# A change to a kernel

A Trainium2 kernel in raw Bass for eight cores. Each change is traced through the code before it is run; then its result is given, and at the end why.

## The inputs

From the reference program:

~~~python
kernel_name = 'mk_sandwich_d2_jaxref_1024_06e271'
~~~

The reference program's inputs, by name, type and shape, before any split over the cores:

~~~text
L0_attn_x: float32 [8, 2048, 1024]
L0_attn_W_qkv: float32 [1024, 3072]
L0_attn_b_qkv: float32 [3072]
L0_attn_W_vconv: float32 [1024, 3]
L0_ffn_W1: float32 [4096, 1024]
L0_ffn_b1: float32 [4096]
L0_ffn_W2: float32 [1024, 4096]
L0_ffn_b2: float32 [1024]
L1_attn_basis: float32 [1024, 256]
L1_attn_q_coeffs: float32 [256, 256]
L1_attn_k_coeffs: float32 [256, 256]
L1_attn_v_coeffs: float32 [256, 256]
L1_attn_o_coeffs: float32 [256, 256]
L1_attn_decay_logit: float32 []
L1_attn_out_scale: float32 []
L1_ffn_ln1_w: float32 [1024]
L1_ffn_ln1_b: float32 [1024]
L1_ffn_ln2_w: float32 [1024]
L1_ffn_ln2_b: float32 [1024]
L1_ffn_smha_sim: float32 [1024, 8]
L1_ffn_smha_gates: float32 [8]
L1_ffn_q_proj: float32 [8, 1024, 128]
L1_ffn_k_proj: float32 [8, 1024, 128]
L1_ffn_v_proj: float32 [8, 1024, 128]
L1_ffn_o_proj: float32 [8, 128, 1024]
L1_ffn_moe_sim: float32 [1024, 8]
L1_ffn_moe_gates: float32 [8]
L1_ffn_w1: float32 [8, 1024, 1024]
L1_ffn_w2: float32 [8, 1024, 1024]
~~~

## The kernel

This version passes the check below. Parts that the changes do not touch are left out, as marked.

~~~python
import numpy as np
from contextlib import ExitStack
import concourse.bass as bass
import concourse.mybir as mybir
from concourse.bass_utils import run_bass_kernel_spmd
F32 = mybir.dt.float32
BF16 = mybir.dt.bfloat16
AF = mybir.ActivationFunctionType
ALU = mybir.AluOpType
AX = mybir.AxisListType
T = 2048
D = 1024
NT = T // 128
ND = D // 128
EPS = 1e-5
# ... lines 16 to 20 left out
WS = REG5 + 32768
# ... lines 22 to 57 left out
    def link(self, ins):
        self.n += 1
        ins.then_inc(self.sem, 1)
        self.eng.wait_ge(self.sem, self.n)
def build():
# ... lines 63 to 75 left out
    def ps(scope, name, shape, dtype):
        return scope.enter_context(nc.psum_tensor(name, shape, dtype))
    idbf = sb("idbf", [128, 128], BF16)
# ... lines 79 to 90 left out
    mhalf = sb("mhalf", [128, 16], F32)
    bst = sb("bst", [128, 4 * 12], F32)
    mvY, mvA, mvO, mvX, mvH, mvF = [sb("mv" + c, [128, 32], F32) for c in "YAOXHF"]
    rY, rA, rO, rX, r14, rH, rF = [sb("rs" + c, [128, 16], F32) for c in ("Y", "A", "O", "X", "N", "H", "F")]
    nmY, nmA, nmO, nm14, nmH, nmF = [sb("nm" + c, [128, 16], F32) for c in ("Y", "A", "O", "N", "H", "F")]
    pt4 = sb("pt4", [128, 16], F32)
# ... lines 97 to 166 left out
    tmd = [at("tmd%d" % k, [128, D], BF16, REG3 + 24576 + 2048 * k) for k in range(2)]
# ... lines 168 to 173 left out
    rfm = [at("rfm%d" % k, [128, 256], BF16, WS + 10240 + 512 * k) for k in range(4)]
# ... lines 175 to 192 left out
    with ExitStack() as z:
        ps_tr = [ps(z, "ps_tr%d" % k, [128, 1024], BF16) for k in range(2)]
        ps_qkv = [ps(z, "ps_qkv%d" % k, [128, 512], F32) for k in range(3)]
        ps_ct = [ps(z, "ps_ct%d" % k, [128, 1024], BF16) for k in range(2)]
        ps_k = ps(z, "ps_k", [128, 64], F32)
    with ExitStack() as z:
        ps_s = ps(z, "ps_s", [128, 2048], F32)
        with ExitStack() as y:
            ps_at = ps(y, "ps_at", [128, 1024], BF16)
        with ExitStack() as y:
            ps_b0 = ps(y, "ps_b0", [128, 512], F32)
            ps_o = ps(y, "ps_o", [128, 1024], F32)
            ps_n2 = ps(y, "ps_n2", [128, 1024], BF16)
    with ExitStack() as z:
        ps_h = [ps(z, "ps_h%d" % k, [128, 512], F32) for k in range(4)]
        ps_y = [ps(z, "ps_y%d" % k, [128, 512], F32) for k in range(3)]
        with ExitStack() as y:
            ps_w = ps(y, "ps_w", [128, 1024], BF16)
        with ExitStack() as y:
            ps_wf = ps(y, "ps_wf", [128, 512], F32)
# ... lines 213 to 221 stand in the diff
                ps_sbf = ps(x, "ps_sbf", [128, 512], F32)
            with ExitStack() as x:
                ps_sab = ps(x, "ps_sab", [128, 1024], BF16)
                ps_sbb = ps(x, "ps_sbb", [128, 1024], BF16)
# ... lines 226 to 230 left out
        ps_ng = ps_sbf[:, 256:392]
    with ExitStack() as z:
        ps_S = ps(z, "ps_S", [128, 2048], F32)
        ps_T = ps(z, "ps_T", [128, 1024], BF16)
        ps_om = ps(z, "ps_om", [128, 1024], F32)
        ps_ag = ps(z, "ps_ag", [128, 512], F32)
    with ExitStack() as z:
        ps_i5 = [ps(z, "ps_i5%s" % nm, [128, 1024], F32) for nm in "ab"]
        ps_m5 = [ps(z, "ps_m5%d" % k, [128, 512], F32) for k in range(4)]
# ... lines 240 to 262 left out
    s_yvar, s_yr, s_x2y = [sem(n) for n in ("y_var", "y_rstd", "x2_made")]
# ... lines 264 to 270 left out
    s_pft, s_pfe, s_dh, s_hu, s_hb, s_q1, s_q1e, s_qd = [
        sem(n) for n in ("pf_transposed", "pf_ready", "state_psum", "state_updated", "state_ready", "q_psum",
                         "q_ready", "q_decayed")]
    s_st, s_ste, s_rr, s_re, s_lo, s_m4, s_r4, s_x3, s_x3st = [
        sem(n) for n in ("st_psum", "st_ready", "r_psum", "r_ready", "l1out_psum", "l1out_stats", "l1out_rstd",
                         "x3_made", "x3_stored")]
    s_m5, s_r5, s_ap5, s_t5, s_e5, s_ng, s_nge, s_gr, s_gx, s_gy, s_rw = [
        sem(n) for n in ("x3_stats", "n1_rstd", "n1_applied", "n1_transposed", "n1_ready", "gate_psum",
# ... lines 279 to 301 left out
    def tile_view(tl, fc, half):
        return bass.AP(tl, half * 8 * D + fc * 128, [[NT * D, 128], [D, 8], [1, 128]])
    def fm_view(tl, i):
        return bass.AP(tl, i * 128, [[ND * T, 128], [T, ND], [1, 128]])
# ... lines 306 to 313 left out
    def grid4(tl, base):
        return bass.AP(tl, 32 * base, [[128, 128], [8, 4], [1, 8]])
    def tiles4(tl, base):
        return bass.AP(tl, 4 * base, [[16, 128], [1, 4], [0, 8]])
    def experts4(tl, mi):
# ... lines 319 to 324 stand in the diff
        return bass.AP(tl, 8 * base + 1, [[32, 128], [2, 4]])
    def xrow(i):
        return X2[:, i * D:(i + 1) * D]
    def wt_dst(j):
        c, r = j // 8, j % 8
        if r < 4:
            return bass.AP(w1c[c % 2], r * 128, [[4096, 128], [512, 8], [1, 128]])
        return bass.AP(w2c[c % 2], (r - 4) * 256, [[4096, 128], [128, 2], [1024, 4], [1, 128]])
    def wt_src(j):
        if j % 8 < 4:
            return ps_w[:]
        return bass.AP(ps_w, 0, [[1024, 128], [512, 2], [128, 4], [1, 128]])
    def tensor_program(t):
        t.wait_ge(s_gid, 1)
        t.wait_ge(s_vconst, 1)
        def n_transposes(i):
# ... lines 341 to 343 left out
            for c in range(ND):
                ins = t.transpose(ps_tr[i % 2][:, c * 128:(c + 1) * 128], n0t[i % 2][:, c * 128:(c + 1) * 128], idbf[:])
# ... lines 346 to 357 left out
        def conv_transposes(fc, q):
# ... lines 359 to 364 left out
            for j in range(8):
                ins = t.transpose(ps_ct[c % 2][:, j * 128:(j + 1) * 128],
                                  src[:, (q % 2) * 1024 + j * 128:(q % 2) * 1024 + (j + 1) * 128], idbf[:])
# ... lines 368 to 402 left out
        def scores(i):
# ... lines 404 to 412 left out
            t.matmul(ps_s[:, W - 128:W], idbf[:], mneg[:], start=False, stop=True).then_inc(s_sps, 1)
# ... lines 414 to 466 left out
        def l1_setup(k):
# ... lines 468 to 481 left out
            else:
                c, half = (k - 6) // 2, k % 2
# ... lines 484 to 507 left out
        def ffn_outer(n):
# ... lines 509 to 514 left out
            for u in range(4):
                for half in range(2):
                    k = 8 * n + 2 * u + half
                    if k >= 3:
                        t.wait_ge(s_yadd, k - 2)
                    for ic in range(4):
                        ins = t.matmul(ps_y[k % 3][:], hf[n % 2][:, ic * 512 + u * 128:ic * 512 + (u + 1) * 128],
                                       w2c[c % 2][:, ic * 1024 + half * 512:ic * 1024 + (half + 1) * 512],
# ... lines 523 to 531 left out
        def proj_unit(k):
            p, e = k // 8, k % 8
            if e == 0:
                t.wait_ge(s_e5, p + 1)
            if k == 0:
                t.wait_ge(s_wq[0], 240)
            if k == 5:
                t.wait_ge(s_wq[1], 144)
            if k >= 2:
                t.wait_ge(s_pja, k - 1)
            for cc in range(ND):
                ins = t.matmul(ps_pj[k % 2][:], n1b[p // 4 % 2][:, cc * 512 + (p % 4) * 128:cc * 512 + (p % 4 + 1) * 128],
                               wqkv[:, e * 3072 + cc * 384:e * 3072 + (cc + 1) * 384],
                               start=(cc == 0), stop=(cc == ND - 1))
            ins.then_inc(s_pj, 1)
            if e == 1 and p > 0:
                qk_transposes(p - 1)
        def qk_transposes(p):
# ... lines 550 to 555 left out
            elif s4 < 4 and p % 4 == 0:
                t.wait_ge(s_pfe, 4 * s4 + 4)
            elif s4 < 4 and p % 4 == 1:
                t.wait_ge(s_ste, 4 * s4 + 4)
            for x in range(2):
                ins = t.transpose(ps_qk[:, x * 128:(x + 1) * 128], qk_tm[p % 2][:, x * 128:(x + 1) * 128], idbf[:])
            ins.then_inc(s_qkt, 1)
# ... lines 563 to 570 stand in the diff
                ins = t.transpose(ps_t[p % 2][:, c * 128:(c + 1) * 128], tmc[p % 2][:, c * 128:(c + 1) * 128], idbf[:])
            ins.then_inc(s_t3, 1)
        def p_matmuls(p):
            t.wait_ge(s_e3, p + 1)
            if p == 0:
                t.wait_ge(s_yadd, 256)
            if p % 4 > 0:
                t.wait_ge(s_pe, p)
            elif p > 0:
                t.wait_ge(s_re, p)
            for c in range(ND):
                ins = t.matmul(ps_pr, n3t[p % 2][:, c * 128:(c + 1) * 128], basis_b[:, c * 256:(c + 1) * 256],
                               start=(c == 0), stop=(c == ND - 1))
            ins.then_inc(s_p, 1)
# ... lines 585 to 595 stand in the diff
                t.matmul(dst[:, 0:128], tok(cc), tok(cc), start=(cc == 0), stop=(cc == ND - 1))
            for cc in range(ND):
                ins = t.matmul(dst[:, 128:136], tok(cc), sim_b[mi][:, cc * 8:(cc + 1) * 8],
                               start=(cc == 0), stop=(cc == ND - 1))
            ins.then_inc(s_ng, 1)
        def n1_gate(p):
            t.wait_ge(s_e5, p + 1)
            if p % 4 > 0:
                t.wait_ge(s_nge, p)
            elif p > 0:
                t.wait_ge(s_qke, p - 1)
            else:
# ... lines 608 to 628 stand in the diff
                if u > 0:
                    t.wait_ge(s_pfe, p)
                elif s4 > 0:
                    t.wait_ge(s_nge, p0)
                    if s4 > 1:
                        t.wait_ge(s_qke, 4 * (s4 - 1))
                for x in range(2):
# ... lines 636 to 642 stand in the diff
                    break
                t.wait_ge(s_pd, p + 1)
                if u < 2:
                    t.wait_ge(s_e3, p0 + 4)
                else:
                    t.wait_ge(s_hu, p - 1)
# ... lines 649 to 652 left out
            for u in range(4):
# ... lines 654 to 659 left out
                for x in range(2):
                    for c in range(2):
                        ins = t.matmul(ps_q1[:, x * 128:(x + 1) * 128], Amat[:, c * 256 + x * 128:c * 256 + (x + 1) * 128],
# ... lines 663 to 669 stand in the diff
                if u > 0:
                    t.wait_ge(s_ste, p)
                elif s4 > 0:
                    t.wait_ge(s_qke, 4 * (s4 - 1) + 1)
                else:
                    t.wait_ge(s_pfe, 4)
                for c in range(2):
                    ins = t.matmul(ps_st, pf[u][:, c * 128:(c + 1) * 128], q1[u][:, c * 128:(c + 1) * 128],
# ... lines 678 to 684 stand in the diff
                t.wait_ge(s_qd, p + 1)
                t.wait_ge(s_hb, p + 1)
                if u > 0:
# ... lines 688 to 690 left out
                for x in range(2):
                    t.matmul(ps_pr[:, x * 128:(x + 1) * 128], p_tm[u][:, x * 128:(x + 1) * 128], STm[u][:],
                             start=True, stop=False)
                    for c in range(2):
                        ins = t.matmul(ps_pr[:, x * 128:(x + 1) * 128], Hb[p % 4][:, c * 256 + x * 128:c * 256 + (x + 1) * 128],
# ... lines 696 to 726 stand in the diff
        def pt_block(i, bg):
            n = cgrp[i] + bg
            j0, j1 = bg * 8, min(i + 1, bg * 8 + 8)
            if bg == 0:
# ... lines 731 to 733 left out
                elif i >= 2:
# ... lines 735 to 737 left out
            for j in range(j0, j1):
                ins = t.transpose(ps_T[:, (j - j0) * 128:(j - j0 + 1) * 128], P2[i % 2][:, j * 128:(j + 1) * 128], idbf[:])
            ins.then_inc(s_ptt, 1)
        def o_proj(i, half):
            if half == 0:
# ... lines 743 to 747 left out
            for e in range(8):
                ins = t.matmul(ps_om[:, half * 512:(half + 1) * 512], afm[i % 2][:, e * 128:(e + 1) * 128],
                               op_b[:, e * 1024 + half * 512:e * 1024 + (half + 1) * 512],
# ... lines 751 to 754 left out
        for it in range(NT + 5):
            if it < NT:
# ... lines 757 to 765 left out
                ins = t.matmul(ps_S[:, W - 128:W], idbf[:], mneg[:], start=False, stop=True)
# ... lines 767 to 787 left out
            if 0 <= i < NT:
# ... lines 789 to 792 left out
                for e in range(8):
                    ins = t.transpose(ps_T[:, e * 128:(e + 1) * 128], asc[i % 2][:, e * 128:(e + 1) * 128], idbf[:])
# ... lines 795 to 851 left out
    def vector_program(v):
        ch = Chain(v, s_dvc)
        nbs = [0]
        def half_stats(src, u):
            for half in range(2):
                ins = v.bn_stats(bst[:, 12 * u + 6 * half:12 * u + 6 * half + 6], src[:, half * 512:(half + 1) * 512])
            ins.then_inc(s_bs, 1)
            nbs[0] += 1
            v.wait_ge(s_bs, nbs[0])
# ... lines 861 to 863 left out
        for i in range(NT + 3):
            if i < NT:
# ... lines 866 to 868 left out
                v.bn_aggr(mvH[:, 2 * i:2 * i + 2], bst[:, 12 * (i % 4):12 * (i % 4) + 12]).then_inc(s_m1, 1)
# ... lines 870 to 874 left out
        for fc in range(ND):
# ... lines 876 to 883 left out
            v.scalar_tensor_tensor(cfm[:, 0:T - 1], vc[:, 1:T], wv_pp[:, fc * 3 + 2:fc * 3 + 3],
                                   cfm[:, 0:T - 1], ALU.mult, ALU.add).then_inc(s_cb, 1)
# ... lines 886 to 892 left out
            if fc == 0:
                v.wait_ge(s_kl, 160)
                v.wait_ge(s_kc, 1)
                for mi in range(2):
                    ch.link(v.tensor_mul(simsq[:], sim_b[mi][:], sim_b[mi][:]))
                    v.tensor_reduce(rn_pp[:, 8 * mi:8 * mi + 8], bass.AP(simsq, 0, [[64, 128], [1, 8], [8, 8]]),
                                    AX.X, ALU.add).then_inc(s_kd, 1)
# ... lines 900 to 917 left out
        def tau_sums():
            v.wait_ge(s_abs, 64)
            v.tensor_reduce(sm[:, 9:10], asums[:, 0:32], AX.X, ALU.add)
            v.tensor_reduce(sm[:, 10:11], asums[:, 32:64], AX.X, ALU.add).then_inc(s_tau, 1)
# ... lines 922 to 930 left out
        for it in range(NT + 2):
            i = it - 2
            if i >= 0:
                v.wait_ge(s_o, i + 1)
                v.scalar_tensor_tensor(o_sb[i % 2][:], D_tm[:, i * D:(i + 1) * D], npii[:, i:i + 1], ps_o[:],
                                       ALU.mult, ALU.add).then_inc(s_oev, 1)
                v.wait_ge(s_oev, i + 1)
                half_stats(o_sb[i % 2], i % 4)
                v.bn_aggr(mvA[:, 2 * i:2 * i + 2], bst[:, 12 * (i % 4):12 * (i % 4) + 12]).then_inc(s_mt, 1)
# ... lines 940 to 944 left out
            if i >= 0:
                v.wait_ge(s_rt, i + 1)
                v.wait_ge(s_xl[i % 4], 16 * (i // 4 + 1))
                v.scalar_tensor_tensor(xin[i % 4][:], o_sb[i % 2][:], rA[:, i:i + 1], xin[i % 4][:],
                                       ALU.mult, ALU.add).then_inc(s_x1m, 1)
                v.wait_ge(s_x1m, i + 1)
                half_stats(xin[i % 4], i % 4)
                v.bn_aggr(mvF[:, 2 * i:2 * i + 2], bst[:, 12 * (i % 4):12 * (i % 4) + 12]).then_inc(s_m2, 1)
            i = it - 1
            if 0 <= i < NT:
# ... lines 955 to 957 left out
                ch.link(v.tensor_reduce(npii[:, i:i + 1], dscr[:], AX.X, ALU.add))
            if it == NT:
                tau_sums()
        def ternary(j):
# ... lines 962 to 969 left out
            v.scalar_tensor_tensor(wtb[j % 2][:], twa, taus[:, 2 * m:2 * m + 1], thr[:],
                                   ALU.is_gt, ALU.add).then_inc(s_wt, 1)
        for j in range(8):
            ternary(j)
        def y_stats(x):
            i = y_order[x]
            if x >= 2:
                v.wait_ge(s_x2y, x - 1)
            half_stats(xrow(i), x % 2)
            v.bn_aggr(mvY[:, 2 * i:2 * i + 2], bst[:, 12 * (x % 2):12 * (x % 2) + 12]).then_inc(s_yvar, 1)
        def x2_make(x):
            i = y_order[x]
            v.wait_ge(s_yr, x + 1)
            v.wait_ge(s_xr[x % 2], 16 * (x // 2 + 1))
            v.scalar_tensor_tensor(xrow(i), xrow(i), rY[:, i:i + 1], xr[x % 2][:],
                                   ALU.mult, ALU.add).then_inc(s_x2y, 1)
        def n3_stats(p):
            half_stats(xrow(15 - p), p % 4)
            v.bn_aggr(mvA[:, 2 * p:2 * p + 2], bst[:, 12 * (p % 4):12 * (p % 4) + 12]).then_inc(s_m3, 1)
        def n3_evict(p):
            v.wait_ge(s_t3, p + 1)
            if p >= 2:
                v.wait_ge(s_p, p - 1)
            v.tensor_copy(n3t[p % 2][:], ps_t[p % 2][:]).then_inc(s_e3, 1)
        v.wait_ge(s_rows, 32)
        for n in range(32):
# ... lines 996 to 999 left out
            if n == 31:
                x2_make(11)
                v.wait_ge(s_x2y, 4)
            for u in range(4):
                i = g_ * 4 + u
                for half in range(2):
                    k = 8 * n + 2 * u + half
                    dd = X2[:, i * D + half * 512:i * D + (half + 1) * 512]
                    v.wait_ge(s_y, k + 1)
                    if c == 0:
                        v.tensor_add(dd, ps_y[k % 3][:], b2_bc[:, half * 512:(half + 1) * 512]).then_inc(s_yadd, 1)
                    else:
                        v.wait_ge(s_yadd, 8 * (4 * c - 4 + g_) + 2 * u + half + 1)
                        v.tensor_add(dd, dd, ps_y[k % 3][:]).then_inc(s_yadd, 1)
                x = 4 * (n - 28) + u
                if 28 <= n < 31:
                    v.wait_ge(s_yadd, 8 * n + 2 * u + 2)
                    y_stats(x)
                    if x > 0:
                        x2_make(x - 1)
                elif n == 31:
                    n3_stats(u)
        v.wait_ge(s_yadd, 256)
        y_stats(12)
        y_stats(13)
# ... lines 1025 to 1035 stand in the diff
            a, w = acc[p % 2], rw1_tm[:, p * 8 + e:p * 8 + e + 1]
            if e == 0:
                v.wait_ge(s_rw, p // 4 + 1)
            v.wait_ge(s_pj, k + 1)
            if k > 0:
                v.wait_ge(s_pja, k)
            if e == 0:
                v.tensor_scalar(a[:], ps_pj[k % 2][:], w, None, ALU.mult).then_inc(s_pja, 1)
            elif e < 7:
                v.scalar_tensor_tensor(a[:], ps_pj[k % 2][:], w, a[:], ALU.mult, ALU.add).then_inc(s_pja, 1)
            else:
                if p >= 2:
                    v.wait_ge(s_qkt, p - 1)
                v.scalar_tensor_tensor(qk_tm[p % 2][:], ps_pj[k % 2][:, 0:256], w, a[:, 0:256], ALU.mult, ALU.add)
                v.scalar_tensor_tensor(v_tm[:, i * 128:(i + 1) * 128], ps_pj[k % 2][:, 256:384], w, a[:, 256:384],
                                       ALU.mult, ALU.add).then_inc(s_pja, 1)
            if e == 1 and p > 0:
                qk_evict(p - 1)
# ... lines 1054 to 1058 left out
        def gate_evict(n, src, col):
            v.wait_ge(s_ng, n + 1)
            ch.link(v.tensor_mul(dscr[:], src[:, 0:128], idf32[:]))
            v.tensor_copy(lgall[:, col * 8:(col + 1) * 8], src[:, 128:136])
            v.tensor_reduce(glst[:, col:col + 1], dscr[:], AX.X, ALU.add).then_inc(s_nge, 1)
            v.wait_ge(s_nge, n + 1)
        def gating(mi, base, rw):
            n = 4 * mi + base
            sl = slice(32 * base, 32 * base + 32)
# ... lines 1068 to 1074 left out
            v.tensor_scalar(act16[:, 4 * base:4 * base + 4], bass.AP(t8a, 32 * base, [[128, 128], [8, 4]]),
# ... lines 1076 to 1083 left out
            ch.link(v.tensor_mul(t8a[:, sl], t8a[:, sl], mka[:, sl]))
            ch.link(v.tensor_reduce(act16[:, 4 * base:4 * base + 4], grid4(t8a, base), AX.X, ALU.add))
            ch.link(v.reciprocal(act16[:, 4 * base:4 * base + 4], act16[:, 4 * base:4 * base + 4]))
# ... lines 1087 to 1111 stand in the diff
                if p >= 4:
# ... lines 1113 to 1119 stand in the diff
                    break
                v.wait_ge(s_dh, p + 1)
                v.wait_ge(s_hb, p + 1)
                v.scalar_tensor_tensor(Hf[:], Hf[:], kpow[:, 257:258], ps_dh[u % 2][:], ALU.mult,
# ... lines 1124 to 1130 stand in the diff
                if p >= 4:
# ... lines 1132 to 1163 stand in the diff
            if it < NT:
                v.wait_ge(s_sp, it + 1)
                v.reduce_max(smx[:, it:it + 1], ps_S[:, 0:128 * (it + 1)], AX.X, negate=True).then_inc(s_mx, 1)
# ... lines 1167 to 1179 left out
            if 0 <= i < NT:
                v.wait_ge(s_om, 2 * i + 2)
                v.scalar_tensor_tensor(xrow(i), xrow(i), rX[:, 15 - i:16 - i], ps_om[:], ALU.mult,
                                       ALU.add).then_inc(s_hs, 1)
                v.wait_ge(s_hs, i + 1)
                half_stats(xrow(i), i % 4)
                v.bn_aggr(mvH[:, 2 * i:2 * i + 2], bst[:, 12 * (i % 4):12 * (i % 4) + 12]).then_inc(s_m7, 1)
            i = it - 1
            if 0 <= i < NT:
# ... lines 1189 to 1191 left out
                v.tensor_tensor(asc[i % 2][:].rearrange("p (e h) -> p e h", e=8),
                                bass.AP(ps_ag, 0, [[512, 128], [0, 8], [1, 128]]),
                                bass.AP(rwr, (i % 2) * 8, [[16, 128], [1, 8], [0, 128]]),
                                ALU.mult).then_inc(s_asc, 1)
            i = it - 5
            if 0 <= i < NT:
                gate_evict(16 + i, ps_ag[:, 128:264], i)
                if i % 4 == 3:
                    gating(1, i // 4, rw2_tm)
        def out_make(i):
            v.wait_ge(s_rF, i + 1)
            v.wait_ge(s_xbF, i + 1)
            v.scalar_tensor_tensor(xrow(i), xrow(i), rF[:, i:i + 1], x3r[i % 4][:], ALU.mult,
                                   ALU.add).then_inc(s_oF, 1)
        for n in range(32):
            e, g_ = n // 4, n % 4
            for u in range(4):
                i = g_ * 4 + u
                for half in range(2):
                    k = 8 * n + 2 * u + half
                    dd = X2[:, i * D + half * 512:i * D + (half + 1) * 512]
# ... lines 1213 to 1215 left out
                    v.scalar_tensor_tensor(dd, ps_m5[k % 4][:], rw2_tm[:, i * 8 + e:i * 8 + e + 1], dd,
                                           ALU.mult, ALU.add).then_inc(s_mev, 1)
                if e == 7:
                    v.wait_ge(s_mev, 8 * n + 2 * u + 2)
                    half_stats(xrow(i), i % 4)
                    v.bn_aggr(mvF[:, 2 * i:2 * i + 2], bst[:, 12 * (i % 4):12 * (i % 4) + 12]).then_inc(s_mF, 1)
# ... lines 1222 to 1224 left out
    def scalar_program(s):
        ch = Chain(s, s_acc)
# ... lines 1227 to 1278 left out
        def p_evict1(i, bg):
# ... lines 1280 to 1284 left out
            s.activation(PT1[:, j0 * 128:j1 * 128], ps_at[:, 0:(j1 - j0) * 128], AF.Identity).then_inc(s_atev, 1)
        def n2a_apply(i):
# ... lines 1287 to 1289 left out
            s.activation(n2t[i % 2][:], xin[i % 4][:], AF.Identity, bias=nmF[:, i:i + 1],
                         scale=rF[:, i:i + 1]).then_inc(s_ap2, 1)
        def n2a_evict(i):
            s.wait_ge(s_t2, i + 1)
            s.activation(fm_view(act_fm, i), ps_n2[:].rearrange("p (c t) -> p c t", c=ND), AF.Identity).then_inc(s_e2, 1)
# ... lines 1295 to 1316 left out
        def wt_evict(j):
            s.wait_ge(s_wtr, j + 1)
            s.activation(wt_dst(j), wt_src(j), AF.Identity).then_inc(s_wev, 1)
# ... lines 1320 to 1325 left out
        def l1_setup_evict(k):
            s.wait_ge(s_su, k + 1)
            if k < 2:
                ins = s.activation(basisT[:, k * 1024:(k + 1) * 1024], ps_w[:], AF.Identity)
            elif k < 6:
                ins = s.activation((Amat if k < 4 else BTm)[:, (k % 2) * 256:(k % 2 + 1) * 256], ps_wf[:, 0:256], AF.Identity)
            else:
                ins = s.activation(Zb[:, (k - 6) * 512:(k - 5) * 512], ps_wf[:], AF.Identity, scale=osc_pp[:, 0:1])
# ... lines 1334 to 1346 left out
        def n3_apply(p):
            s.wait_ge(s_r3, p // 4 + 1)
            if p >= 2:
                s.wait_ge(s_t3, p - 1)
            s.activation(tmc[p % 2][:], xrow(15 - p), AF.Identity, bias=nmA[:, p:p + 1],
                         scale=rA[:, p:p + 1]).then_inc(s_ap3, 1)
        def p_evict(p):
            s.wait_ge(s_p, p + 1)
            if p >= 4:
# ... lines 1356 to 1362 stand in the diff
                         scale=r14[:, p:p + 1]).then_inc(s_ap5, 1)
        def n1_evict(p):
            s.wait_ge(s_t5, p + 1)
            if p >= 8 and p % 4 == 0:
# ... lines 1367 to 1388 stand in the diff
                if p >= 4:
                    s.wait_ge(s_st, p - 3)
                    s.wait_ge(s_qd, p - 3)
                s.activation(q1[u][:], ps_q1, AF.Identity).then_inc(s_q1e, 1)
            for u in range(4):
# ... lines 1394 to 1397 left out
                s.activation(rfm[u][:], ps_pr, AF.Identity).then_inc(s_re, 1)
            n1_apply(p0)
            n1_apply(p0 + 1)
            n1_evict(p0)
            n1_apply(p0 + 2)
# ... lines 1403 to 1409 stand in the diff
                s.wait_ge(s_mx, it + 1)
                if it >= 2:
                    s.wait_ge(s_ptt, cgrp[it - 1])
# ... lines 1413 to 1415 left out
            if 0 <= i < NT:
# ... lines 1417 to 1419 left out
                s.activation(afm[i % 2][:], ps_T[:], AF.Identity).then_inc(s_ate, 1)
            i = it - 3
            if 0 <= i < NT:
# ... lines 1423 to 1425 left out
                s.activation(tmh[i % 2][:], xrow(i), AF.Identity, bias=nmH[:, i:i + 1],
                             scale=rH[:, i:i + 1]).then_inc(s_ap7, 1)
            i = it - 4
            if 0 <= i < NT:
                s.wait_ge(s_t7, i + 1)
                for c in range(ND):
                    ins = s.activation(act_fm[:, c * T + i * 128:c * T + (i + 1) * 128],
                                       ps_T[:, c * 128:(c + 1) * 128], AF.Identity,
# ... lines 1434 to 1438 left out
        def x3_shift(i):
            s.wait_ge(s_x3r[i % 4], 16 * (i // 4 + 1))
            s.wait_ge(s_rF, i + 1)
            s.activation(x3r[i % 4][:], x3r[i % 4][:], AF.Identity, bias=nmF[:, i:i + 1]).then_inc(s_xbF, 1)
# ... lines 1443 to 1454 left out
    def gpsimd_program(g):
        ch = Chain(g, s_poc)
        ch.link(g.iota(idbf[:], [[1, 128]], base=0, channel_multiplier=-1, allow_small_or_imprecise_dtypes=True))
        g.tensor_single_scalar(idbf[:], idbf[:], 0.0, ALU.is_equal).then_inc(s_gid, 1)
        ch.link(g.memset(mhalf[:], -0.5))
# ... lines 1460 to 1469 left out
        for i in range(NT):
            g.wait_ge(s_m1, i + 1)
            ch.link(g.tensor_scalar(pt4[:, 0:1], mvH[:, 2 * i + 1:2 * i + 2], EPS, 1.0, ALU.add, ALU.mult))
            ch.link(g.tensor_tensor(rH[:, i:i + 1], pt4[:, 0:1], mhalf[:, 0:1], ALU.pow))
            g.tensor_scalar(nmH[:, i:i + 1], mvH[:, 2 * i:2 * i + 1], rH[:, i:i + 1], -1.0,
                            ALU.mult, ALU.mult).then_inc(s_r1, 1)
            if i == 1:
                g.wait_ge(s_bql, 16)
                g.tensor_scalar(bqs[:], bq_pp[:, 0:8], 1.0 / 32.0, 0.0, ALU.mult, ALU.add).then_inc(s_bq, 1)
# ... lines 1479 to 1512 left out
        for i in range(NT):
            g.wait_ge(s_mt, i + 1)
            ch.link(g.tensor_scalar(pt4[:, 0:1], rsum[:, i:i + 1], rsum[:, i:i + 1], EPS, ALU.mult, ALU.mult))
            ch.link(g.tensor_tensor(pt4[:, 0:1], pt4[:, 0:1], mvA[:, 2 * i + 1:2 * i + 2], ALU.add))
            g.tensor_tensor(rA[:, i:i + 1], pt4[:, 0:1], mhalf[:, 0:1], ALU.pow).then_inc(s_rt, 1)
# ... lines 1518 to 1520 left out
            ch.link(g.tensor_scalar(pt4[:, 1:2], mvF[:, 2 * i + 1:2 * i + 2], EPS, 1.0, ALU.add, ALU.mult))
            ch.link(g.tensor_tensor(rF[:, i:i + 1], pt4[:, 1:2], mhalf[:, 0:1], ALU.pow))
# ... lines 1523 to 1538 left out
        def moa_weights(e):
            for x, nm in enumerate(("q_proj", "k_proj", "v_proj")):
                g.dma_start(out=bass.AP(wqkv, e * 3072 + x * 128, [[24576, 128], [384, 8], [1, 128]]),
                            in_=inp["L1_ffn_" + nm][e * 1024:(e + 1) * 1024, :].rearrange("(c p) h -> p c h", p=128)
                            ).then_inc(s_wq[e // 5], 16)
        def y_rstd(x):
            i = y_order[x]
            g.wait_ge(s_yvar, x + 1)
            ch.link(g.tensor_scalar(pt4[:, 0:1], mvY[:, 2 * i + 1:2 * i + 2], EPS, 1.0, ALU.add, ALU.mult))
            g.tensor_tensor(rY[:, i:i + 1], pt4[:, 0:1], mhalf[:, 0:1], ALU.pow).then_inc(s_yr, 1)
# ... lines 1549 to 1551 left out
        v4, w4 = pt4[:, 0:4], pt4[:, 4:8]
        def n3_rstd(s4):
            g4 = slice(4 * s4, 4 * s4 + 4)
            g.wait_ge(s_m3, 4 * s4 + 4)
            ch.link(g.tensor_scalar(v4, var4(mvA, s4), EPS, 1.0, ALU.add, ALU.mult))
# ... lines 1557 to 1562 stand in the diff
            moa_weights(e)
        for x in range(12):
            y_rstd(x)
        n3_rstd(0)
        for x in range(12, 16):
            y_rstd(x)
# ... lines 1569 to 1576 stand in the diff
                g.wait_ge(s_kd, 7)
                if p >= 4:
                    g.wait_ge(s_dh, p - 3)
                g.tensor_scalar(pd[u][:], p_tm[u][:], kpow[:, 256:257], 0.0, ALU.mult, ALU.add).then_inc(s_pd, 1)
            for u in range(4):
# ... lines 1582 to 1587 left out
                else:
                    g.wait_ge(s_hu, p)
                    g.tensor_copy(Hb[p % 4], Hf[:]).then_inc(s_hb, 1)
            for u in range(4):
# ... lines 1592 to 1595 left out
                g.tensor_tensor(qd[u][:].rearrange("p (c t) -> p c t", c=2), q1[u][:].rearrange("p (c t) -> p c t", c=2),
                                bass.AP(kpow, 128, [[258, 128], [0, 2], [1, 128]]), ALU.mult).then_inc(s_qd, 1)
            if s4 == 0:
                g.wait_ge(s_y, 256)
# ... lines 1600 to 1622 stand in the diff
        g.wait_ge(s_pj, 128)
        g.dma_start(out=op_b[:].rearrange("p (e c) -> p e c", e=8),
# ... lines 1625 to 1627 left out
        def gate_rnorm(base):
            g.wait_ge(s_nge, 16 + 4 * base + 4)
            ch.link(g.tensor_scalar(v4, glst[:, 4 * base:4 * base + 4], 1e-24, 1.0, ALU.max, ALU.mult))
            g.tensor_tensor(den16[:, 4 * base:4 * base + 4], v4, mhalf[:, 0:4], ALU.pow).then_inc(s_gr, 1)
# ... lines 1632 to 1642 left out
        for i in range(NT):
            g.wait_ge(s_m7, i + 1)
            ch.link(g.tensor_scalar(pt4[:, 0:1], mvH[:, 2 * i + 1:2 * i + 2], EPS, 1.0, ALU.add, ALU.mult))
            ch.link(g.tensor_tensor(rH[:, i:i + 1], pt4[:, 0:1], mhalf[:, 0:1], ALU.pow))
# ... lines 1647 to 1656 left out
        for i in range(NT):
            g.wait_ge(s_mF, i + 1)
            ch.link(g.tensor_scalar(pt4[:, 0:1], mvF[:, 2 * i + 1:2 * i + 2], EPS, 1.0, ALU.add, ALU.mult))
            ch.link(g.tensor_tensor(rF[:, i:i + 1], pt4[:, 0:1], mhalf[:, 0:1], ALU.pow))
            ch.link(g.tensor_scalar(pt4[:, 1:2], mvF[:, 2 * i:2 * i + 1], rF[:, i:i + 1], -1.0, ALU.mult, ALU.mult))
            ch.link(g.tensor_tensor(pt4[:, 1:2], pt4[:, 1:2], nmY[:, i:i + 1], ALU.add))
            ch.link(g.tensor_tensor(pt4[:, 1:2], pt4[:, 1:2], nmT[:, i:i + 1], ALU.add))
            g.tensor_tensor(nmF[:, i:i + 1], pt4[:, 1:2], nmO[:, 15 - i:16 - i], ALU.add).then_inc(s_rF, 1)
    def sync_program(q):
# ... lines 1666 to 1678 left out
        def abs_load(k):
# ... lines 1680 to 1682 left out
            elif k >= 28:
                q.wait_ge(s_abs, k - 3)
            elif k >= 2:
# ... lines 1686 to 1711 left out
        for x in range(NT):
            i = y_order[x]
            if x >= 2:
                q.wait_ge(s_x2y, x - 1)
            q.dma_start(out=xr[x % 2][:], in_=x1_sc[i * 128:(i + 1) * 128, :]).then_inc(s_xr[x % 2], 16)
        for p in range(NT):
            i = 15 - p
            q.wait_ge(s_x3, p + 1)
            q.dma_start(out=x4_sc[i * 128:(i + 1) * 128, :], in_=xrow(i)).then_inc(s_x3st, 16)
        q.wait_ge(s_x3st, 256)
        q.wait_ge(s_mi, 112)
        for i in range(NT + 4):
            if i >= 4:
                q.wait_ge(s_oF, i - 3)
                q.dma_start(out=out[(i - 4) * 128:(i - 3) * 128, :], in_=xrow(i - 4)).then_inc(s_out, 16)
# ... lines 1727 to 1750 left out
~~~

## The check

Each version is built for the chip and then run in the instruction-level simulator with its race detector on. The run must end, and the outputs must be finite and agree with the reference within bounds. A version can fail by a data race, a semaphore race, a deadlock, NaN or inf, wrong values, a read of memory that it has not written, or a refusal by the build. The simulator fills memory that was never written with NaN and refuses most reads of bytes that still belong to an earlier tile.

## Change 1, to the kernel above

~~~diff
--- before.py
+++ after.py
@@ -213,9 +213,11 @@
     with ExitStack() as z:
         with ExitStack() as y:
             ps_t = [ps(y, "ps_t%d" % k, [128, 1024], BF16) for k in range(2)]
+            ps_n1 = [ps(y, "ps_n1%d" % k, [128, 1024], BF16) for k in range(2)]
         with ExitStack() as y:
             ps_dh = [ps(y, "ps_dh%d" % k, [128, 512], F32) for k in range(2)]
-            ps_lo = ps(y, "ps_lo", [128, 1024], F32)
+        with ExitStack() as y:
+            ps_lo = [ps(y, "ps_lo%d" % k, [128, 1024], F32) for k in (1, 0)][::-1]
             ps_pj = [ps(y, "ps_pj%d" % k, [128, 384], F32) for k in range(2)]
             with ExitStack() as x:
                 ps_sa = ps(x, "ps_sa", [128, 512], F32)
@@ -319,6 +321,10 @@
         return bass.AP(tl, 8 * mi, [[16, 128], [0, 4], [1, 8]])
     def top4(tl, base, k, e):
         return bass.AP(tl, 32 * base + k, [[128, 128], [8, 4], [0, e]])
+    def mean2(tl, j):
+        return bass.AP(tl, 4 * j, [[32, 128], [2, 2]])
+    def var2(tl, j):
+        return bass.AP(tl, 4 * j + 1, [[32, 128], [2, 2]])
     def mean4(tl, base):
         return bass.AP(tl, 8 * base, [[32, 128], [2, 4]])
     def var4(tl, base):
@@ -563,8 +569,7 @@
         def n3_transposes(p):
             t.wait_ge(s_ap3, p + 1)
             if p % 4 < 2:
-                if p >= 4:
-                    t.wait_ge(s_e5, p - 1)
+                t.wait_ge(s_x3, p // 4 * 4)
             else:
                 t.wait_ge(s_e3, p - 1)
             for c in range(ND):
@@ -585,11 +590,11 @@
         def n1_transposes(p):
             t.wait_ge(s_ap5, p + 1)
             if p % 4 < 2:
-                t.wait_ge(s_hu, min(p // 4 * 4 + 4, 15))
+                t.wait_ge(s_x3, p // 4 * 4 + 3)
             else:
                 t.wait_ge(s_e5, p - 1)
             for c in range(ND):
-                ins = t.transpose(ps_t[p % 2][:, c * 128:(c + 1) * 128], tmd[p % 2][:, c * 128:(c + 1) * 128], idbf[:])
+                ins = t.transpose(ps_n1[p % 2][:, c * 128:(c + 1) * 128], tmd[p % 2][:, c * 128:(c + 1) * 128], idbf[:])
             ins.then_inc(s_t5, 1)
         def gate_matmuls(n, tok, mi, dst):
             for cc in range(ND):
@@ -608,21 +613,20 @@
                 t.wait_ge(s_ste, 4)
             gate_matmuls(p, lambda cc: n1b[p // 4 % 2][:, cc * 512 + (p % 4) * 128:cc * 512 + (p % 4 + 1) * 128],
                          0, ps_ng)
-        for s4 in range(5):
+        n3_transposes(0)
+        n3_transposes(1)
+        p_matmuls(0)
+        n3_transposes(2)
+        p_matmuls(1)
+        n3_transposes(3)
+        p_matmuls(2)
+        p_matmuls(3)
+        for s4 in range(4):
             k = 32 * (s4 - 1)
             p0 = 4 * s4
-            if s4 == 4:
-                for x in range(32):
-                    proj_unit(k + x)
-                break
-            n3_transposes(p0)
-            n3_transposes(p0 + 1)
-            for u in range(4):
-                p_matmuls(p0 + u)
-                if s4 > 0:
-                    proj_unit(k + u)
-                if u < 2:
-                    n3_transposes(p0 + u + 2)
+            if s4 > 0:
+                proj_unit(k)
+                proj_unit(k + 1)
             for u in range(4):
                 p = p0 + u
                 t.wait_ge(s_pe, p + 1)
@@ -636,7 +640,7 @@
                     ins = t.transpose(ps_pf[:, x * 128:(x + 1) * 128], p_tm[u][:, x * 128:(x + 1) * 128], idbf[:])
                 ins.then_inc(s_pft, 1)
                 if s4 > 0:
-                    proj_unit(k + 4 + u)
+                    proj_unit(k + 2 + u)
             for u in range(4):
                 p = p0 + u
                 if p == 15:
@@ -663,7 +667,7 @@
                                        pf[u][:, c * 128:(c + 1) * 128], start=(c == 0), stop=(c == 1))
                 ins.then_inc(s_q1, 1)
                 if s4 > 0:
-                    proj_unit(k + 8 + u)
+                    proj_unit(k + 6 + u)
             for u in range(4):
                 p = p0 + u
                 t.wait_ge(s_q1e, p + 1)
@@ -678,7 +682,7 @@
                                    start=(c == 0), stop=(c == 1))
                 ins.then_inc(s_st, 1)
                 if s4 > 0:
-                    proj_unit(k + 12 + u)
+                    proj_unit(k + 10 + u)
             for u in range(4):
                 p = p0 + u
                 t.wait_ge(s_ste, p + 1)
@@ -696,31 +700,59 @@
                                        qd[u][:, c * 128:(c + 1) * 128], start=False, stop=(c == 1))
                 ins.then_inc(s_rr, 1)
                 if s4 > 0:
-                    proj_unit(k + 16 + u)
+                    proj_unit(k + 14 + u)
             for u in range(4):
                 p = p0 + u
                 t.wait_ge(s_re, p + 1)
-                if p > 0:
-                    t.wait_ge(s_x3, p)
+                if u == 0:
+                    t.wait_ge(s_e5, p0)
+                elif u == 1:
+                    t.wait_ge(s_hu, min(p0 + 4, 15))
+                else:
+                    t.wait_ge(s_x3, p - 1)
                 for half in range(2):
                     for c in range(2):
-                        ins = t.matmul(ps_lo[:, half * 512:(half + 1) * 512], rfm[u][:, c * 128:(c + 1) * 128],
+                        ins = t.matmul(ps_lo[u % 2][:, half * 512:(half + 1) * 512], rfm[u][:, c * 128:(c + 1) * 128],
                                        Zb[:, c * 1024 + half * 512:c * 1024 + (half + 1) * 512],
                                        start=(c == 0), stop=(c == 1))
                 ins.then_inc(s_lo, 1)
                 if s4 > 0:
-                    proj_unit(k + 20 + 2 * u)
-                    proj_unit(k + 21 + 2 * u)
+                    proj_unit(k + 18 + 2 * u)
+                    proj_unit(k + 19 + 2 * u)
             n1_transposes(p0)
             n1_transposes(p0 + 1)
-            for u in range(4):
-                if s4 > 0:
-                    proj_unit(k + 28 + u)
-                if u >= 1:
-                    n1_gate(p0 + u - 1)
-                if u < 2:
-                    n1_transposes(p0 + u + 2)
+            if s4 > 0:
+                proj_unit(k + 26)
+            n1_gate(p0)
+            n1_transposes(p0 + 2)
+            n1_gate(p0 + 1)
+            if s4 > 0:
+                proj_unit(k + 27)
+            n1_transposes(p0 + 3)
+            if s4 < 3:
+                n3_transposes(p0 + 4)
+                n3_transposes(p0 + 5)
+            if s4 > 0:
+                proj_unit(k + 28)
+            n1_gate(p0 + 2)
+            if s4 < 3:
+                p_matmuls(p0 + 4)
+                n3_transposes(p0 + 6)
             n1_gate(p0 + 3)
+            if s4 > 0:
+                proj_unit(k + 29)
+            if s4 < 3:
+                p_matmuls(p0 + 5)
+                n3_transposes(p0 + 7)
+                p_matmuls(p0 + 6)
+            if s4 > 0:
+                proj_unit(k + 30)
+            if s4 < 3:
+                p_matmuls(p0 + 7)
+            if s4 > 0:
+                proj_unit(k + 31)
+        for x in range(32):
+            proj_unit(96 + x)
         qk_transposes(15)
         def n2_tok(i):
             return lambda cc: act_fm[:, cc * T + i * 128:cc * T + (i + 1) * 128]
@@ -1025,11 +1057,9 @@
         n3_evict(0)
         n3_evict(1)
         x2_make(12)
+        n3_evict(2)
         x2_make(13)
-        y_stats(14)
-        y_stats(15)
-        x2_make(14)
-        x2_make(15)
+        n3_evict(3)
         def proj_add(k):
             p, e = k // 8, k % 8
             i = 15 - p
@@ -1087,25 +1117,20 @@
             v.tensor_tensor(grid4(rw, base), grid4(t8a, base), tiles4(act16, base), ALU.mult).then_inc(s_rw, 1)
             v.wait_ge(s_rw, n + 1)
         ch.link(v.memset(Hf[:], 0.0))
-        for s4 in range(5):
+        def l1_update(p):
+            i, u = 15 - p, p % 4
+            v.wait_ge(s_r4, p + 1)
+            v.scalar_tensor_tensor(xrow(i), ps_lo[u % 2][:], rO[:, p:p + 1], xrow(i), ALU.mult,
+                                   ALU.add).then_inc(s_x3, 1)
+            v.wait_ge(s_x3, p + 1)
+            half_stats(xrow(i), u)
+            v.bn_aggr(mvX[:, 2 * p:2 * p + 2], bst[:, 12 * u:12 * u + 12]).then_inc(s_m5, 1)
+        for s4 in range(4):
             k = 32 * (s4 - 1)
             p0 = 4 * s4
-            if s4 == 4:
-                for x in range(32):
-                    proj_add(k + x)
-                break
-            if s4 == 1:
-                v.wait_ge(s_x2y, 16)
             if s4 > 0:
-                for u in range(4):
-                    n3_stats(p0 + u)
-                n3_evict(p0)
-                n3_evict(p0 + 1)
-            for u in range(4):
-                if s4 > 0:
-                    proj_add(k + u)
-                if u < 2:
-                    n3_evict(p0 + u + 2)
+                proj_add(k)
+                proj_add(k + 1)
             for u in range(4):
                 p = p0 + u
                 v.wait_ge(s_pft, p + 1)
@@ -1113,7 +1138,7 @@
                     v.wait_ge(s_st, p - 3)
                 v.tensor_copy(pf[u][:], ps_pf).then_inc(s_pfe, 1)
                 if s4 > 0:
-                    proj_add(k + 4 + u)
+                    proj_add(k + 2 + u)
             for u in range(4):
                 p = p0 + u
                 if p == 15:
@@ -1124,7 +1149,7 @@
                                        ALU.add).then_inc(s_hu, 1)
             if s4 > 0:
                 for u in range(4):
-                    proj_add(k + 8 + u)
+                    proj_add(k + 6 + u)
             for u in range(4):
                 p = p0 + u
                 v.wait_ge(s_st, p + 1)
@@ -1132,32 +1157,55 @@
                     v.wait_ge(s_rr, p - 3)
                 v.tensor_tensor(STm[u][:], ps_st, kpow[:, 0:128], ALU.mult).then_inc(s_ste, 1)
                 if s4 > 0:
-                    proj_add(k + 12 + u)
+                    proj_add(k + 10 + u)
             if s4 > 0:
                 for u in range(4):
-                    proj_add(k + 16 + u)
+                    proj_add(k + 14 + u)
+            else:
+                y_stats(14)
+                x2_make(14)
+                y_stats(15)
+                x2_make(15)
+                v.wait_ge(s_x2y, 16)
             for u in range(4):
                 p = p0 + u
-                i = 15 - p
                 v.wait_ge(s_lo, p + 1)
-                half_stats(ps_lo, u)
+                half_stats(ps_lo[u % 2], u)
                 v.bn_aggr(mvO[:, 2 * p:2 * p + 2], bst[:, 12 * u:12 * u + 12]).then_inc(s_m4, 1)
+                if u > 0:
+                    l1_update(p - 1)
                 if s4 > 0:
-                    proj_add(k + 20 + 2 * u)
-                    proj_add(k + 21 + 2 * u)
-                v.wait_ge(s_r4, p + 1)
-                v.scalar_tensor_tensor(xrow(i), ps_lo[:], rO[:, p:p + 1], xrow(i), ALU.mult,
-                                       ALU.add).then_inc(s_x3, 1)
-                v.wait_ge(s_x3, p + 1)
-                half_stats(xrow(i), u)
-                v.bn_aggr(mvX[:, 2 * p:2 * p + 2], bst[:, 12 * u:12 * u + 12]).then_inc(s_m5, 1)
-            for u in range(4):
-                if s4 > 0:
-                    proj_add(k + 28 + u)
-                if u >= 1:
-                    gate_evict(p0 + u - 1, ps_ng, p0 + u - 1)
+                    proj_add(k + 18 + 2 * u)
+                    proj_add(k + 19 + 2 * u)
+            l1_update(p0 + 3)
+            if s4 < 3:
+                for u in range(4):
+                    n3_stats(p0 + 4 + u)
+            if s4 > 0:
+                proj_add(k + 26)
+            gate_evict(p0, ps_ng, p0)
+            gate_evict(p0 + 1, ps_ng, p0 + 1)
+            if s4 > 0:
+                proj_add(k + 27)
+            if s4 < 3:
+                n3_evict(p0 + 4)
+                n3_evict(p0 + 5)
+            if s4 > 0:
+                proj_add(k + 28)
+            gate_evict(p0 + 2, ps_ng, p0 + 2)
+            if s4 < 3:
+                n3_evict(p0 + 6)
             gate_evict(p0 + 3, ps_ng, p0 + 3)
+            if s4 > 0:
+                proj_add(k + 29)
+            if s4 < 3:
+                n3_evict(p0 + 7)
             gating(0, s4, rw1_tm)
+            if s4 > 0:
+                proj_add(k + 30)
+                proj_add(k + 31)
+        for x in range(32):
+            proj_add(96 + x)
         qk_evict(15)
         v.wait_ge(s_x3st, 256)
         for it in range(NT + 6):
@@ -1356,7 +1404,7 @@
                 s.wait_ge(s_rr, p - 3)
             s.activation(p_tm[p % 4][:], ps_pr, AF.Identity).then_inc(s_pe, 1)
         def n1_apply(p):
-            s.wait_ge(s_r5, p // 4 + 1)
+            s.wait_ge(s_r5, p // 2 + 1)
             if p >= 2:
                 s.wait_ge(s_t5, p - 1)
             s.activation(tmd[p % 2][:], xrow(15 - p), AF.Identity, bias=nm14[:, p:p + 1],
@@ -1367,22 +1415,22 @@
                 s.wait_ge(s_pj, 8 * (p - 4))
             for c in range(ND):
                 ins = s.activation(n1b[p // 4 % 2][:, c * 512 + (p % 4) * 128:c * 512 + (p % 4 + 1) * 128],
-                                   ps_t[p % 2][:, c * 128:(c + 1) * 128], AF.Identity,
+                                   ps_n1[p % 2][:, c * 128:(c + 1) * 128], AF.Identity,
                                    bias=lnw_pp[:, 8 + c:9 + c], scale=lnw_pp[:, c:c + 1])
             ins.then_inc(s_e5, 1)
         def gate_exp(mi, base):
             s.wait_ge(s_gx, 4 * mi + base + 1)
             s.activation(t8a[:, 32 * base:32 * base + 32], lgall[:, 32 * base:32 * base + 32],
                          AF.Exp).then_inc(s_gy, 1)
+        n3_apply(0)
+        n3_apply(1)
+        n3_apply(2)
+        p_evict(0)
+        n3_apply(3)
+        for p in range(1, 4):
+            p_evict(p)
         for s4 in range(4):
             p0 = 4 * s4
-            n3_apply(p0)
-            n3_apply(p0 + 1)
-            n3_apply(p0 + 2)
-            p_evict(p0)
-            n3_apply(p0 + 3)
-            for u in range(1, 4):
-                p_evict(p0 + u)
             for u in range(4):
                 p = p0 + u
                 s.wait_ge(s_q1, p + 1)
@@ -1403,7 +1451,17 @@
             n1_evict(p0 + 1)
             n1_apply(p0 + 3)
             n1_evict(p0 + 2)
+            if s4 < 3:
+                n3_apply(p0 + 4)
             n1_evict(p0 + 3)
+            if s4 < 3:
+                n3_apply(p0 + 5)
+                p_evict(p0 + 4)
+                n3_apply(p0 + 6)
+                p_evict(p0 + 5)
+                n3_apply(p0 + 7)
+                p_evict(p0 + 6)
+                p_evict(p0 + 7)
             gate_exp(0, s4)
         for it in range(NT + 6):
             if it < NT:
@@ -1557,6 +1615,26 @@
             ch.link(g.tensor_tensor(rA[:, g4], v4, mhalf[:, 0:4], ALU.pow))
             ch.link(g.tensor_tensor(w4, mean4(mvA, s4), rA[:, g4], ALU.mult))
             g.tensor_scalar(nmA[:, g4], w4, -1.0, 0.0, ALU.mult, ALU.add).then_inc(s_r3, 1)
+        def l1_rstd(p):
+            g.wait_ge(s_m4, p + 1)
+            ch.link(g.tensor_scalar(pt4[:, 0:1], mvO[:, 2 * p + 1:2 * p + 2], EPS, 1.0, ALU.add, ALU.mult))
+            g.tensor_tensor(rO[:, p:p + 1], pt4[:, 0:1], mhalf[:, 0:1], ALU.pow).then_inc(s_r4, 1)
+            g.wait_ge(s_r4, p + 1)
+            ch.link(g.tensor_scalar(nmO[:, p:p + 1], mvO[:, 2 * p:2 * p + 1], rO[:, p:p + 1], -1.0,
+                                    ALU.mult, ALU.mult))
+        def n1_rstd(j):
+            g2 = slice(2 * j, 2 * j + 2)
+            v2, w2 = pt4[:, 0:2], pt4[:, 4:6]
+            g.wait_ge(s_m5, 2 * j + 2)
+            ch.link(g.tensor_scalar(v2, var2(mvX, j), EPS, 1.0, ALU.add, ALU.mult))
+            ch.link(g.tensor_tensor(rX[:, g2], v2, mhalf[:, 0:2], ALU.pow))
+            ch.link(g.tensor_tensor(v2, rX[:, g2], rX[:, g2], ALU.mult))
+            ch.link(g.tensor_tensor(v2, v2, var2(mvX, j), ALU.mult))
+            ch.link(g.tensor_scalar(v2, v2, EPS, 1.0, ALU.add, ALU.mult))
+            ch.link(g.tensor_tensor(v2, v2, mhalf[:, 0:2], ALU.pow))
+            ch.link(g.tensor_tensor(r14[:, g2], v2, rX[:, g2], ALU.mult))
+            ch.link(g.tensor_tensor(w2, mean2(mvX, j), r14[:, g2], ALU.mult))
+            g.tensor_scalar(nm14[:, g2], w2, -1.0, 0.0, ALU.mult, ALU.add).then_inc(s_r5, 1)
         g.wait_ge(s_y, 224)
         g.wait_ge(s_wtr, 64)
         for e in range(5):
@@ -1569,8 +1647,6 @@
         for s4 in range(4):
             p0 = 4 * s4
             g4 = slice(p0, p0 + 4)
-            if s4 > 0:
-                n3_rstd(s4)
             for u in range(4):
                 p = p0 + u
                 g.wait_ge(s_pe, p + 1)
@@ -1600,23 +1676,11 @@
                 for e in range(5, 8):
                     moa_weights(e)
             for u in range(4):
-                p = p0 + u
-                g.wait_ge(s_m4, p + 1)
-                ch.link(g.tensor_scalar(pt4[:, 0:1], mvO[:, 2 * p + 1:2 * p + 2], EPS, 1.0, ALU.add, ALU.mult))
-                g.tensor_tensor(rO[:, p:p + 1], pt4[:, 0:1], mhalf[:, 0:1], ALU.pow).then_inc(s_r4, 1)
-                g.wait_ge(s_r4, p + 1)
-                ch.link(g.tensor_scalar(nmO[:, p:p + 1], mvO[:, 2 * p:2 * p + 1], rO[:, p:p + 1], -1.0,
-                                        ALU.mult, ALU.mult))
-            g.wait_ge(s_m5, p0 + 4)
-            ch.link(g.tensor_scalar(v4, var4(mvX, s4), EPS, 1.0, ALU.add, ALU.mult))
-            ch.link(g.tensor_tensor(rX[:, g4], v4, mhalf[:, 0:4], ALU.pow))
-            ch.link(g.tensor_tensor(v4, rX[:, g4], rX[:, g4], ALU.mult))
-            ch.link(g.tensor_tensor(v4, v4, var4(mvX, s4), ALU.mult))
-            ch.link(g.tensor_scalar(v4, v4, EPS, 1.0, ALU.add, ALU.mult))
-            ch.link(g.tensor_tensor(v4, v4, mhalf[:, 0:4], ALU.pow))
-            ch.link(g.tensor_tensor(r14[:, g4], v4, rX[:, g4], ALU.mult))
-            ch.link(g.tensor_tensor(w4, mean4(mvX, s4), r14[:, g4], ALU.mult))
-            g.tensor_scalar(nm14[:, g4], w4, -1.0, 0.0, ALU.mult, ALU.add).then_inc(s_r5, 1)
+                l1_rstd(p0 + u)
+                if u >= 2:
+                    n1_rstd(2 * s4 + u - 2)
+            if s4 < 3:
+                n3_rstd(s4 + 1)
             g.wait_ge(s_nge, p0 + 4)
             ch.link(g.tensor_scalar(v4, glst[:, g4], 1e-24, 1.0, ALU.max, ALU.mult))
             g.tensor_tensor(den16[:, g4], v4, mhalf[:, 0:4], ALU.pow).then_inc(s_gr, 1)
~~~

### Trace

1. Hunks in order.
 - PSUM: adds `ps_n1[0..1]`; `ps_dh` gets its own scope; `ps_lo` becomes two tensors allocated in the order 1, 0.
 - Views `mean2`/`var2` added over the stats tiles.
 - Tensor: `n3_transposes` waits on `s_x3`; `n1_transposes` waits on `s_x3` and writes `ps_n1`.
 - Tensor main loop: group 0's n3/p work is hoisted, later groups' n3/p moves to the previous trip's end, projection units shift by two, and the layer-out matmul uses `ps_lo[u % 2]` with new waits.
 - Vector: `n3_evict(2)` and `(3)` are hoisted; `y_stats(14)`, `y_stats(15)`, `x2_make(14)`, `x2_make(15)` move into trip 0 of the loop; `l1_update` lags one step.
 - Scalar: `n1_apply` waits `s_r5 >= p // 2 + 1`; the `n3_apply` and `p_evict` calls move as on tensor.
 - Gpsimd: `l1_rstd` and `n1_rstd` become functions, the latter per pair; `n3_rstd(s4 + 1)` moves to the trip's end.

2. Banks. Each [128, 1024] BF16 tensor is 2 KiB, one bank; each [128, 1024] F32 tensor is two.
 - First scope: `ps_t` on 0, 1 and `ps_n1` on 2, 3.
 - Second: `ps_dh` on 0, 1.
 - Third: `ps_lo[1]` on 0, 1 and `ps_lo[0]` on 2, 3 after the `[::-1]`, then `ps_pj` from 4 as before.
 The small tensors therefore start where they did, and total size does not grow.

3. Can the layer-out matmul overwrite live banks?
 - u=0 (banks 2, 3) waits `s_e5 >= p0`, so every earlier `ps_n1` read is done.
 - u=1 (banks 0, 1) waits `s_hu >= min(p0 + 4, 15)`, so every `ps_dh` read is done; for p0=12 that is all 15 increments.
 - u=2, 3 wait `s_x3 >= p - 1`, so update p-2 has left that buffer.
 No overlap here.

4. Can the transposes collide with `ps_lo`? `n1_transposes(p0)` waits `s_x3 >= p0 + 3`, which covers update p0+2, the last read of `ps_lo[0]`. `n3_transposes(p0 + 4)` waits `s_x3 >= p0 + 4`, which covers update p0+3, the last read of `ps_lo[1]`. The PSUM page of the Trainium skill makes same-bank access by two engines an error; these waits keep the two apart.

5. `dh` for u<2 waits `s_e3 >= p0 + 4`, so all four `ps_t` evictions are done before banks 0, 1 are reused. Closed.

6. Shifted `qk_transposes`. They run at local units 1, 9, 17, 25. Unit 9 is now after q1 u=3, before the st loop; the wait `s_qke >= 4 * (s4 - 1) + 1` at st u=0 matches. Unit 17 follows rr u=3, after all st; unit 25 follows lo u=3, and `n1_gate(p0)` waits `s_qke >= p0 - 1`. The order is consistent in the printed lines; some qk waits are left out.

7. Pair statistics. `var2(mvX, j)` starts at 4j+1, step 2, count 2: columns 4j+1 and 4j+3, the variances of p=2j and 2j+1. `n1_rstd(j)` waits `s_m5 >= 2j + 2`. Scalar p=0, 1 wait `s_r5 >= 1`, p=2, 3 wait 2, p=15 waits 8; eight increments exist. The views and counts agree.

8. Lagged update in trip 0. Vector u=1 issues stats for lo(1), then update(0) waiting `s_r4 >= 1`. Gpsimd produces that from `s_m4 >= 1`. At u=2, `l1_rstd(2)` needs `s_m4 >= 3`, raised before update(1); then `n1_rstd(0)` needs `s_m5 >= 2`, raised by update(1). No cycle among these, provided gpsimd gets this far.

9. Hoisted n3 start. Tensor: n3_t 0, n3_t 1, p_mm 0, n3_t 2, p_mm 1, n3_t 3, p_mm 2, p_mm 3. Vector: `n3_evict(2)` needs `s_t3 >= 3`, `s_p >= 1`; `n3_evict(3)` needs `s_t3 >= 4`, `s_p >= 2`. Scalar `n3_apply(3)` follows `p_evict(0)`, which needs `s_p >= 1`. All of these can be met, so tensor, scalar and vector reach trip 0.

10. Do the moved `y_stats(14)` and `y_stats(15)` still serve gpsimd in time? `s_yvar` rises once per `y_stats`. Before the loop vector calls x=0..11 (n=28, 29, 30, four each), then `y_stats(12)` and `y_stats(13)`: 14 increments. The next comes from `y_stats(14)` in the `else:` branch of trip 0, after the pf loop, the `s_dh` loop and the STm loop.

 Gpsimd still runs, before its s4 loop, `for x in range(12, 16): y_rstd(x)`, and `y_rstd(x)` begins with `g.wait_ge(s_yvar, x + 1)`. At x=14 it needs 15 and sees 14. The first loop instruction that raises `s_pd`, `g.tensor_scalar(pd[u][:], ...)`, lies behind that wait in the same program.

11. Can vector reach `y_stats(14)` without gpsimd?
 - Vector finishes its pf evictions: tensor's pf transposes need `s_pe` from scalar, available.
 - Then for p=0 it executes `v.wait_ge(s_dh, p + 1)` and `v.wait_ge(s_hb, p + 1)`.
 - `s_dh` comes from tensor's dh matmul, which first executes `t.wait_ge(s_pd, p + 1)`.
 - `s_pd` comes only from gpsimd, stopped at x=14. `s_hb` also comes from gpsimd's later Hb writes.

 The cycle: gpsimd waits `s_yvar >= 15` from vector; vector waits `s_dh >= 1` from tensor (and `s_hb` from gpsimd); tensor waits `s_pd >= 1` from gpsimd. Each engine runs its own program in order, so timing cannot change it. The old code issued all four y_stats before the loop, which is why gpsimd could pass x=15 then.

12. Is another source of `s_yvar` possible? Printed, only the `bn_aggr` inside `y_stats` raises it; the removed calls stood right after `x2_make(13)`, and nothing in the new text replaces them there. The left-out lines just after `y_rstd` cannot help, since the wait precedes them.

13. Remaining places, briefly. At a trip's end, tensor's p_mm(p0+7) precedes `proj_unit(k + 31)`, scalar's `gate_exp(s4)` follows `p_evict(p0 + 7)`, and vector's `n3_evict(p0 + 7)` precedes `gating`. The waits follow that order, with no second cycle. `p_matmuls(p0 + 4)` waits `s_re >= p0 + 4`, so `ps_pr` is free. `n1_evict(8)` needs `s_pj >= 32`, issued by the end of trip 1.

14. Weighing. The PSUM reassignment and the pair statistics appear sound, with no race or illegal operand found on the way. The moved y statistics make a three-engine cycle in trip 0, on every schedule, before any output is written. The forecast is a deadlock: gpsimd at `s_yvar >= 15`, tensor at `s_pd >= 1`, vector at `s_dh >= 1`.

Verdict before the run: it deadlocks (chance of passing: 3 in 100).

### Result

The version deadlocked.

~~~text
DeadlockException: Deadlock detected!
simulate(): machine quiescent with 5 timeline(s) still parked — deadlock:
  Core 0: DVE waits for PE, PE waits for PL, PL waits for DVE.
  Core 0: DVE is stuck at I-16012 (EventSemaphore, just before kernel.py:1148): state_psum (Sem189) is 0 and must be >= 1. PE I-5763 (Matmult, kernel.py:654) would add 1, but comes 3 instructions after I-5760, where PE is stuck; 14 more instructions would add to it.
  Core 0: PE is stuck at I-5760 (EventSemaphore, just before kernel.py:654): p_decayed (Sem186) is 0 and must be >= 1. PL I-21141 (TensorScalarPtr, kernel.py:1656) would add 1, but comes 16 instructions after I-21125, where PL is stuck; 15 more instructions would add to it.
  Core 0: PL is stuck at I-21125 (EventSemaphore, just before kernel.py:1605): y_var (Sem165) is 14 and must be >= 15. DVE I-16036 (BNStatsAggregate, kernel.py:1011) would add 1, but comes 24 instructions after I-16012, where DVE is stuck; 1 more instruction would add to it.
  Core 0: SP is stuck at I-22231 (EventSemaphore, just before kernel.py:1784): x3_made (Sem202) is 0 and must be >= 1. DVE I-16060 (TensorScalarPtr, kernel.py:1123) would add 1, but comes 48 instructions after I-16012, where DVE is stuck; 15 more instructions would add to it.
  Core 0: ACT is stuck at I-19564 (EventSemaphore, just before kernel.py:1440): q_psum (Sem192) is 0 and must be >= 1. PE I-5781 (Matmult, kernel.py:666) would add 1, but comes 21 instructions after I-5760, where PE is stuck; 15 more instructions would add to it.
~~~

## Trying a fix

Steps 10 and 11 found this ring: PL holds `y_var` at 14 of 15 in `y_rstd(14)`, PE needs `p_decayed`, DVE needs `state_psum`. The moved `y_stats(14)` set it off; gpsimd's matching `y_rstd` calls must move into trip 0 too, behind the `qd` loop.

~~~diff
--- before.py
+++ after.py
@@ -1643,5 +1643,5 @@
             y_rstd(x)
         n3_rstd(0)
-        for x in range(12, 16):
+        for x in range(12, 14):
             y_rstd(x)
         for s4 in range(4):
@@ -1673,4 +1673,6 @@
                                 bass.AP(kpow, 128, [[258, 128], [0, 2], [1, 128]]), ALU.mult).then_inc(s_qd, 1)
             if s4 == 0:
+                y_rstd(14)
+                y_rstd(15)
                 g.wait_ge(s_y, 256)
                 for e in range(5, 8):
~~~

Gpsimd now supplies `s_pd`, `s_hb` and `s_qd` before it waits for `s_yvar` 15 and 16. Vector raises these after its STm loop, which needs none of the later gpsimd work, and gets `s_yr` 15 and 16 before its layer-out statistics. All 16 calls remain in order. The uses of `pt4` stay in one program. The remaining risk is a hidden race in the overlapped n3 and gate work, whose waits are partly left out. Chance of passing: 86 in 100.

The patched version passed the check.

The run confirms that the ring is gone and that no further fault shows in the simulator; the patched version was not run on a chip. The patch cures the fault and keeps vector's move of `y_stats(14)` and `y_stats(15)`. Gpsimd does not hold `y_var`, as the try put it: gpsimd waits for it, and only vector raises it. Nor must gpsimd's calls be the ones to move: issuing vector's two `y_stats` calls before its loop is another place to mend.

## Why change 1 failed

The deciding rule, from the code and the message: each program meets its waits in order, so an increment behind a wait cannot help satisfy it.

In the passing kernel all four late `y_stats` calls stood before vector's loop, so gpsimd could finish its `y_rstd` calls before either program entered trip 0.

A chip would hang too (not run): the hang page of the Trainium skill lists unsatisfiable semaphore waits as a cause of hangs.

The trace in hindsight. Steps 10 to 12 decided it, and they hold.

Step 6 rested partly on left-out qk waits, as it said. The failing run stopped in trip 0, before the layer-out work, and so tested nothing of steps 3, 4, 7, 8 and 13. The patched version keeps those lines and passes, which supports them in the simulator only. Step 9 is borne out by the stuck points. The trace named no second fault, and the passing run shows none.

To carry over. When a producer's calls move behind a loop's waits on one engine, count what its semaphore reaches before that loop and compare it with every wait the consumer engine meets ahead of its own part of the loop. A wait for more than that count deadlocks only where a wait ahead of the missing increment needs, directly or through another engine, work that the consumer does behind its own wait.
